# A change to a kernel

A Trainium2 kernel in raw Bass. Each change is traced through the code before it is run; then its result is given, and at the end why.

## The inputs

From the reference program:

~~~python
kernel_name = 'mk_flamingo_gated_d4_seqx_r8_97fbf6'
~~~

The reference program's inputs, by name, type and shape:

~~~text
x: float32 [2, 512, 128]
ctx_1024: float32 [2, 77, 128]
mask_1x1xSxS2_bk1: bool [1, 1, 512, 77]
mask_BxSx1_ik1: int32 [2, 512, 1]
g_xattn: float32 [4]
g_ffn: float32 [4]
L0_xattn_Wq: float32 [128, 128]
L0_xattn_Wk: float32 [128, 128]
L0_xattn_Wv: float32 [128, 128]
L0_xattn_Wp: float32 [128, 128]
L0_xattn_bp: float32 [128]
L0_xattn_lq1: float32 [4]
L0_xattn_lk1: float32 [4]
L0_xattn_lq2: float32 [4]
L0_xattn_lk2: float32 [4]
L0_xattn_subln_w: float32 [8]
L0_ffn_router_w: float32 [128, 8]
L0_ffn_w1: float32 [8, 128, 512]
L0_ffn_w2: float32 [8, 512, 128]
L1_xattn_Wq: float32 [128, 128]
L1_xattn_bq: float32 [128]
L1_xattn_Wk: float32 [128, 128]
L1_xattn_bk: float32 [128]
L1_xattn_Wv: float32 [128, 128]
L1_xattn_bv: float32 [128]
L1_xattn_Wo: float32 [128, 128]
L1_xattn_bo: float32 [128]
L1_ffn_W_r: float32 [128, 128]
L1_ffn_W_k: float32 [128, 128]
L1_ffn_W_v: float32 [128, 128]
L1_ffn_mu_r: float32 [128]
L1_ffn_mu_k: float32 [128]
L2_xattn_Wq: float32 [128, 128]
L2_xattn_bq: float32 [128]
L2_xattn_Wk: float32 [128, 128]
L2_xattn_bk: float32 [128]
L2_xattn_Wv: float32 [128, 128]
L2_xattn_bv: float32 [128]
L2_xattn_Wo: float32 [128, 128]
L2_xattn_bo: float32 [128]
L2_ffn_router_w: float32 [8, 128]
L2_ffn_router_bias: float32 [8]
L2_ffn_sw1: float32 [128, 256]
L2_ffn_sw3: float32 [128, 256]
L2_ffn_sw2: float32 [256, 128]
L2_ffn_ew1: float32 [8, 128, 128]
L2_ffn_ew2: float32 [8, 128, 128]
L3_xattn_Wq: float32 [128, 128]
L3_xattn_bq: float32 [128]
L3_xattn_Wk: float32 [128, 128]
L3_xattn_bk: float32 [128]
L3_xattn_Wv: float32 [128, 128]
L3_xattn_bv: float32 [128]
L3_xattn_Wo: float32 [128, 128]
L3_xattn_bo: float32 [128]
L3_ffn_mosa_router_w: float32 [128, 8]
L3_ffn_mosa_wqkv: float32 [128, 8, 192]
L3_ffn_mosa_wo: float32 [512, 128]
L3_ffn_dense_wqkv: float32 [128, 8, 192]
L3_ffn_dense_wo: float32 [512, 128]
~~~

## The kernel

This version passes the check below. Parts that the changes do not touch are left out, as marked.

~~~python
from contextlib import ExitStack
import numpy as np
import concourse.bass as bass
from concourse import mybir
F32 = mybir.dt.float32
I32 = mybir.dt.int32
U8 = mybir.dt.uint8
ALU = mybir.AluOpType
ACT = mybir.ActivationFunctionType
AX = mybir.AxisListType
D = 128
B = 2
T = 512
N = B * T
NT = N // 128
TB = T // 128
SK = 77
# ... lines 18 to 20 left out
EPS = 1e-5
# ... lines 22 to 24 left out
ATTN = [dict(layer=0, nsub=4, nh=8, qd=32, mrow=32, scale=0.5),
        dict(layer=2, nsub=2, nh=8, qd=64, mrow=64, scale=8 ** -0.5),
        dict(layer=3, nsub=2, nh=4, qd=64, mrow=64, scale=128 ** -0.5)]
for _c in ATTN:
    _c["rows"] = _c["nh"] * SK
# ... lines 30 to 36 left out
HP = 64
# ... lines 38 to 41 left out
for _b in range(B):
    SPARSE += [(_b, s) for s in ("gather", "angles", "turn0", "swapped", "qk", "v", "turn1", "scores", "turn2",
                                 "weights", "turn3", "sums", "out0", "out1")]
# ... lines 45 to 47 left out
def slot(u, j):
    n = 3 * (u - FIRST_SPARSE) + j
    return SLOTS[n] if 0 <= n < len(SLOTS) else (0, None)
def signals(c):
    units = B * c["nsub"]
    parts = units * len(c["chunks"])
    first = B if c["layer"] == 0 else 0
# ... lines 55 to 62 stand in the diff
def columns(*widths):
    at, out = 0, {}
    for name, w in widths:
        out[name] = (at, at + w)
        at += w
    out["_"] = at
    return out
CONST = columns(("ident", 128), ("center", 128), ("tri", 128), ("ones", 128), ("mean", 1),
                ("head8", 16), ("head8mean", 16), ("block8", 128), ("firstw", 64), ("slot0", 64),
# ... lines 72 to 78 left out
def constants():
    c = np.zeros((128, CONST["_"]), np.float32)
# ... lines 81 to 84 left out
    put("ident", np.eye(128))
# ... lines 86 to 90 left out
    put("head8mean", (p[:, None] // 8 == np.arange(16)) / 8.0)
# ... lines 92 to 105 left out
    d = np.zeros((128, CONST3["_"]), np.float32)
# ... lines 107 to 120 left out
    def minus(nh, copies):
        m = np.zeros((nh, copies, nh, SK), np.float32)
        for h in range(nh):
            m[h, :, h] = -1.0
        return m.reshape(nh, -1)
    return {"const": c, "const3": d,
            "minus0": minus(8, 8), "minus1": minus(8, 4), "minus2": minus(4, 4)}
def build(nc, A, out):
    with ExitStack() as ctx:
# ... lines 130 to 136 left out
        PS = ctx.enter_context(nc.psum_tensor("PS", [128, 8, 512], F32))
        cst = sb("cst", [128, CONST["_"]])
        cst3 = sb("cst3", [128, CONST3["_"]])
        cols = sb("cols", [128, COLS["_"]])
        rows = sb("rows", [1, ROWS["_"]])
# ... lines 142 to 164 left out
        def C(name, p=128):
            lo, hi = CONST[name]
            return cst[0:p, lo:hi]
# ... lines 168 to 176 left out
        ident = C("ident")
        sq = sb("sq", [128, B, T])
# ... lines 179 to 185 left out
        small = sb("small", [128, 16])
# ... lines 187 to 193 left out
        va8 = sb("va8", [128, B, 2, 5, 72])
        VA = [va8, va8, sb("va16", [128, B, 2, 3, 68])]
        PTB = sb("PTB", [128, 8, T])
        QA = PTB[:].rearrange("p (b s) t -> p b s t", b=B)
        mx = sb("mx", [128, B, 4, TB, 8])
        PT = sb("PT", [128, 4, T])
        OT = sb("OT", [128, B, 2, T])
# ... lines 201 to 207 stand in the diff
        rmsr = sb("rmsr", [128, B, TB, 16])
        yb = sb("yb", [128, B, T])
        keep = wmoe[:, E * F:E * F + 5 * T].rearrange("p (c t) -> p c t", c=5)
        mbias = sb("mbias", [128, TB, SK])
# ... lines 212 to 218 stand in the diff
        eo = sb("eo", [128, 2, 128])
        destb = sq[:].rearrange("p b t -> p (b t)")
        gateb = xc[:].rearrange("p b t -> p (b t)")
        kf = sb("kf", [SK, B, 128])
        vs = sb("vs", [SK, B, 128])
        kvm = sb("kvm", [128, B, 128])
        ksh = sb("ksh", [128, B, 16])
        rt = sb("rt", [128, 10, 64])
        QK = [wmoe[:, 0:4 * T].rearrange("p (j t) -> p j t", j=4),
              wmoe[:, 4 * T:8 * T].rearrange("p (j t) -> p j t", j=4), PTB[:, 4:8]]
        AVT = wmoe[:, 8 * T:16 * T].rearrange("p (b n t) -> p b n t", b=B, n=4)
        GT = [sq[:, 0, :], sq[:, 1, :], xc[:, 0, :], xc[:, 1, :]]
        xg = att[:, 0, :]
        sqk = OT[0:64, 0]
        spv = OT[0:64, 1]
        spp = att[0:64, 1, :]
# ... lines 235 to 257 left out
        lot = {name: n for n, group in enumerate(loads) for name, _ in group}
        @block.sync
        def _(sp):
            for n, group in enumerate(loads):
# ... lines 262 to 265 left out
                for name, dst in group:
                    if name == "minus0":
                        sp.wait_ge(S("pool_set"), 1)
                    shape, src = dst.shape, A[name]
# ... lines 270 to 273 left out
                    sp.dma_start(dst, src).then_inc(S(f"loaded_{n}"), 16)
# ... lines 275 to 281 left out
        class Chain:
            def __init__(self, eng, name):
                self.eng, self.name, self.n = eng, name, 0
            def __call__(self, ins):
                self.n += 1
                ins.then_inc(S(self.name), 1)
# ... lines 288 to 290 left out
        def _(pe):
            def mm(o, l, r, start=True, stop=True):
                return nc.tensor.matmul(o, l, r, start=start, stop=stop, skip_group_check=True)
            def ln_centre(i, b):
# ... lines 295 to 298 left out
                mm(PS[:, centre_bank(i, b), :], C("center"), xb[b]).then_inc(S("ln_centered"), 1)
# ... lines 300 to 304 left out
            def ln_spread(i, b):
                pe.wait_ge(S("ln_rstd"), 2 * i + b + 1)
                for t in range(TB):
                    last = nc.tensor.transpose(PS[:, 2 * b + 1, t * 128:(t + 1) * 128],
                                               rstd[:, b, t:t + 1].to_broadcast([128, 128]), ident)
# ... lines 310 to 314 left out
            def context(a, w, vbias):
                c = ATTN[a]
                nsub, qd, chunks = c["nsub"], c["qd"], c["chunks"]
                s_ = lambda n: S("at_" + n)
                arrived(pe, *(["ctx", "wa0"] if a == 0 else [f"wa{c['layer']}"]))
                for s in range(nsub):
# ... lines 321 to 332 left out
            def attention(a, i, w):
                c = ATTN[a]
                nsub, nh, qd, mr = c["nsub"], c["nh"], c["qd"], c["mrow"]
# ... lines 336 to 341 left out
                for b in range(B):
# ... lines 343 to 345 left out
                    else:
                        if b == 1:
                            pe.wait_ge(s_("v_placed"), before(a, "v_placed") + 2)
                        for s in range(nsub):
                            mm(PS[0:qd, 4 + 2 * b + s, :], w[:, 0, s * qd:(s + 1) * qd], h[b]).then_inc(s_("query"), 1)
                units = [(b, s) for b in range(B) for s in range(nsub)]
# ... lines 352 to 354 left out
                def scores(u):
                    b, s = units[u]
                    if s == 0:
                        pe.wait_ge(s_("k_built"), before(a, "k_built") + nsub * (b + 1))
                        pe.wait_ge(s_("q_placed"), before(a, "q_placed") + nsub * (b + 1))
# ... lines 360 to 367 left out
                def maxima(u):
                    b, s = units[u]
                    pe.wait_ge(s_("max_taken"), before(a, "max_taken") + TB * (u + 1))
                    if u == 0:
                        pe.wait_ge(s_("q_placed"), before(a, "q_placed") + nsub * B)
                    for name, n in cleared(u):
                        pe.wait_ge(s_(name), before(a, name) + n)
# ... lines 375 to 385 stand in the diff
                    pe.wait_ge(s_("max_placed"), before(a, "max_placed") + u + 1)
                    def pv(j):
                        g = u * nc_ + j
                        m = chunks[j][1]
# ... lines 390 to 397 stand in the diff
                        if g >= 2:
                            pe.wait_ge(s_("probs"), before(a, "probs") + g - 1)
                        mm(PS[0:m, 4 + g % 2, :], KA[a][:, b, s, c0:c0 + m],
                           QA[:, b, s, :]).then_inc(s_("shifted"), 1)
                        if j >= 1:
                            pv(j - 1)
                        if j == 2 and u + 1 < len(units):
                            maxima(u + 1)
                        elif j >= 1:
                            step()
# ... lines 408 to 464 stand in the diff
                scores(0)
                maxima(0)
# ... lines 467 to 480 stand in the diff
                pe.wait_ge(s_("y_placed"), before(a, "y_placed") + B)
            def moe():
                arrived(pe, "rw0")
                for b in range(B):
                    if b == 0:
                        ln_centre(1, 1)
# ... lines 487 to 490 left out
                    for t in range(TB):
                        n = b * TB + t
                        nc.tensor.transpose(PS[:, 4 + b, t * 128:(t + 1) * 128], h[b][:, t * 128:(t + 1) * 128], ident)
# ... lines 494 to 499 left out
                mm(PS[:, 7, 0:64], C("tri"), rt[:, 3, :], stop=False)
                mm(PS[:, 7, 0:64], C("ones"), rt[:, 4, :], start=False).then_inc(S("moe_cum"), 1)
                for t in range(NT):
                    pe.wait_ge(S("moe_G"), t + 1)
                    for k in range(2):
                        last = mm(PS[:, k, :], htok[:, t, :], G[:, t % 2, k * 512:(k + 1) * 512],
# ... lines 506 to 510 left out
                for t in range(NT):
                    last = nc.tensor.transpose(PS[:, 4 + t // 4, (t % 4) * 128:(t % 4) * 128 + 128],
                                               r8t[:, 5, t:t + 1].to_broadcast([128, 128]), ident)
                last.then_inc(S("moe_slots"), 1)
                for t in range(NT):
                    last = nc.tensor.transpose(PS[:, 6 + t // 4, (t % 4) * 128:(t % 4) * 128 + 128],
                                               r8t[:, 6, t:t + 1].to_broadcast([128, 128]), ident)
# ... lines 518 to 537 left out
                def combine(e):
                    pe.wait_ge(S("moe_eo"), e + 1)
                    pe.wait_ge(S("moe_GT"), e + 1)
                    for k in range(2):
                        last = mm(PS[:, 2 + k, :], eo[:, e % 2, :], G[:, e % 2, k * 512:(k + 1) * 512],
                                  start=(e == 0), stop=(e == E - 1))
                    last.then_inc(S("moe_combined"), 1)
# ... lines 545 to 552 left out
            def linear():
# ... lines 554 to 581 left out
                for b in range(B):
                    pe.wait_ge(S("lin_att"), b + 1)
                    mm(PS[:, 6 + b, :], wa1[:, 3, :], att[:, b, :]).then_inc(S("lin_proj"), 1)
            def rwkv():
                layernorm(3)
                arrived(pe, "wf1")
                for b in range(B):
# ... lines 589 to 591 left out
                    mm(PS[:, 5 + 2 * b, :], wf1[:, 1, :], sq[:, b, :]).then_inc(S("mix_up"), 1)
                for b in range(B):
                    pe.wait_ge(S("mix_k2"), b + 1)
                    mm(PS[:, 2 * b, :], wf1[:, 2, :], att[:, b, :]).then_inc(S("mix_v"), 1)
            def experts():
                arrived(pe, "sw13", "sw2", "ew1", "ew2")
                def ups(n):
# ... lines 599 to 605 left out
                    else:
                        e = j - 2
                        mm(PS[:, 2 + n % 2, :], ew1[:, e, :], h[b]).then_inc(S("ex_up"), 1)
                        for t in range(TB):
                            at = (b * TB + t) * 8 + e
# ... lines 611 to 637 left out
            def final_layer():
# ... lines 639 to 683 left out
                def weigh(u, k):
# ... lines 685 to 690 left out
                    at = hd // 2 * 192 + hd % 2 * 64
                    mm(PS[:, 6, k * 128:512], VD[b * TB + k][:, at:at + 128], PTB[:, g % 4, k * 128:512],
                       start=(k == 0), stop=(k == 3)).then_inc(S("d_weighed"), 1)
                def dens(p):
                    if p == NU // 2 - 1:
                        pe.wait_ge(S("d_den"), NU)
                    for t in range(TB):
                        last = mm(PS[:, 0, 2 * t:2 * t + 2], dend[:, p % 2, t * 128:(t + 1) * 128], ident[:, 0:128:64])
                    last.then_inc(S("d_dens"), 1)
                def spread(p):
                    pe.wait_ge(S("d_wide"), p + 1)
                    for t in range(TB):
                        last = nc.tensor.transpose(PS[:, 1, t * 128:(t + 1) * 128], wide[:, t * 128:(t + 1) * 128], ident)
                    last.then_inc(S("d_spread"), 1)
                def sparse(b, s):
# ... lines 706 to 711 left out
                    heads = [slice(hd * 64, hd * 64 + 64) for hd in range(8)]
# ... lines 713 to 796 left out
                for u in range(NU):
# ... lines 798 to 814 left out
                    if z == 1 and r > 0:
                        dens(r - 1)
# ... lines 817 to 821 left out
                    if z == 1 and r > 0:
                        spread(r - 1)
                    sparse(*slot(u, 2))
                pe.wait_ge(S("d_normed"), NU // 2 - 1)
                dens(NU // 2 - 1)
                spread(NU // 2 - 1)
# ... lines 828 to 837 left out
        def _(act):
            A_ = nc.scalar.activation
            def ln_squares(i, b):
                act.wait_ge(S("ln_centered"), 2 * i + b + 1)
                A_(sq[:, b, :], PS[:, centre_bank(i, b), :], ACT.Square).then_inc(S("ln_act"), 1)
# ... lines 843 to 846 left out
            def context(a, kbias, kfunc, obias):
                c = ATTN[a]
                nsub, qd = c["nsub"], c["qd"]
                s_ = lambda n: S("at_" + n)
                act.wait_ge(s_("keys"), before(a, "keys") + 1)
                if a > 0:
                    act.wait_ge(s_("k_built"), before(a, "k_built"))
                    A_(small[:, 11 + a:12 + a], PS[:, KBANK[a], 400:401], ACT.Identity, bias=V(obias))
                for s in range(nsub):
                    src = PS[0:qd, KBANK[a] + s // 2, (s % 2) * 154:(s % 2) * 154 + 154]
                    dst = kT[0:qd, s, :]
                    if a > 0:
                        last = A_(dst, src, kfunc, bias=V(kbias, qd, s))
                    else:
                        last = nc.scalar.copy(dst, src)
                last.then_inc(s_("k_placed"), 1)
            def attention(a, i, qbias):
                c = ATTN[a]
                nsub, nh, qd, mr = c["nsub"], c["nh"], c["qd"], c["mrow"]
# ... lines 866 to 870 left out
                for b in range(B):
                    for s in range(nsub):
# ... lines 873 to 876 left out
                        else:
                            act.wait_ge(s_("query"), before(a, "query") + nsub * b + s + 1)
                            A_(QA[0:qd, b, s, :], PS[0:qd, 4 + 2 * b + s, :], ACT.Identity,
                               bias=V(qbias, qd, s)).then_inc(s_("q_placed"), 1)
                units = [(b, s) for b in range(B) for s in range(nsub)]
                chunks = c["chunks"]
                def place(u):
# ... lines 884 to 892 stand in the diff
                        A_(rmsr[:, b, :, :], rms[:, b, :].rearrange("p (t n) -> p t n", t=TB),
                           ACT.Sqrt).then_inc(s_("rms_r"), 1)
                def project(b):
                    act.wait_ge(s_("projected"), before(a, "projected") + b + 1)
                    A_(yb[:, b, :], PS[:, 7, :], ACT.Identity,
                       bias=V("bp") if a == 0 else small[:, 11 + a:12 + a]).then_inc(s_("y_placed"), 1)
                todo = []
                def step():
                    if todo:
                        todo.pop(0)()
                nothing = lambda: None
                place(0)
                for u, (b, s) in enumerate(units):
                    for j, (c0, m) in enumerate(chunks):
# ... lines 907 to 910 left out
                        A_(PT[0:m, g % 4, :], PS[0:m, 4 + g % 2, :], ACT.Exp,
                           scale=c["scale"]).then_inc(s_("probs"), 1)
                        if j == 2 and u + 1 < len(units):
                            place(u + 1)
                        elif j >= 1:
                            step()
                    if len(chunks) == 3:
# ... lines 918 to 927 stand in the diff
            def moe():
                ln_squares(1, 1)
                for b in range(B):
                    act.wait_ge(S("moe_logits"), b + 1)
                    nc.scalar.copy(htok[:, b * TB:(b + 1) * TB, :],
                                   PS[:, 4 + b, :].rearrange("p (t f) -> p t f", t=TB)).then_inc(S("moe_htok"), 1)
                act.wait_ge(S("moe_diff"), 1)
                A_(rt[:, 2, :], rt[:, 1, :], ACT.Exp).then_inc(S("moe_exp"), 1)
# ... lines 936 to 943 left out
                for e in range(E):
# ... lines 945 to 947 left out
                    A_(hid[:, e % 2, :], PS[:, 4 + e % 2, :], ACT.Gelu_apprx_tanh).then_inc(S("moe_gelu"), 1)
            def linear():
# ... lines 950 to 953 left out
                for b in range(B):
                    act.wait_ge(S("lin_proj"), b + 1)
                    act.wait_ge(S("lin_att"), b + 1)
                    A_(yb[:, b, :], PS[:, 6 + b, :], ACT.Identity, bias=V("bo1")).then_inc(S("lin_y"), 1)
            def rwkv():
                layernorm(3)
                for b in range(B):
                    act.wait_ge(S("mix_up"), 2 * b + 1)
                    A_(yb[:, b, :], PS[:, 4 + 2 * b, :], ACT.Sigmoid).then_inc(S("mix_act"), 1)
                    act.wait_ge(S("mix_up"), 2 * b + 2)
                    A_(PTB[:, b, :], PS[:, 5 + 2 * b, :], ACT.Relu).then_inc(S("mix_act"), 1)
            def experts():
                ln_squares(5, 1)
                act.wait_ge(S("ex_logits"), 1)
                A_(rt[:, 0, :], PS[:, 6, 0:64], ACT.Sigmoid).then_inc(S("ex_sig"), 1)
                for n in range(20):
# ... lines 970 to 972 left out
                    A_(PTB[:, 4 + n % 4, :], PS[:, 2 + n % 2, :],
                       ACT.Silu if n < 4 else ACT.Gelu).then_inc(S("ex_act"), 1)
            def final_layer():
# ... lines 976 to 982 left out
                def router(b):
# ... lines 984 to 986 left out
                    nc.scalar.copy(htok[:, b * TB:(b + 1) * TB, :],
# ... lines 988 to 997 left out
                def sparse(b, s):
# ... lines 999 to 1007 left out
                    elif s == "swapped":
                        act.wait_ge(S("sp_product"), made(b, s))
                        A_(sps[:, 0, :], PS[64:128, 7, 0:8], ACT.Exp, scale=-1.0).then_inc(S("sp_gate"), 1)
                    elif s == "scores":
                        act.wait_ge(S("sp_diff"), b + 1)
                        A_(spp, sdiff, ACT.Exp, scale=HP ** -0.5).then_inc(S("sp_p"), 1)
# ... lines 1014 to 1028 left out
                for u in range(NU):
                    r, z = divmod(u, 2)
                    for k in range(4):
# ... lines 1032 to 1035 left out
                        A_(PTB[:, g % 4, k * 128:512], PS[:, 4 + g % 2, k * 128:512], ACT.Exp,
                           scale=HP ** -0.5).then_inc(S("d_probs"), 1)
# ... lines 1038 to 1054 left out
            A_(tg[:], V("g"), ACT.Tanh).then_inc(S("gates"), 1)
            act.wait_ge(S("lam_dots"), 2)
            A_(small[:, 2:4], small[:, 0:2], ACT.Exp).then_inc(S("gates"), 1)
# ... lines 1058 to 1066 left out
        def _(dve):
            link = Chain(dve, "dve_own")
            v = nc.vector
            def ln_eps(i, b):
                dve.wait_ge(S("ln_var"), 2 * i + b + 1)
                v.tensor_scalar(veps[:, b, :], PS[:, 2 * b + 1, 0:TB], EPS, None, ALU.add).then_inc(S("ln_veps"), 1)
# ... lines 1073 to 1081 left out
            def widen(dst, src, width):
                n = src.shape[2]
                return v.tensor_copy(dst.rearrange("p (t n w) -> p t n w", t=TB, n=n),
                                     src.unsqueeze(3).to_broadcast([128, TB, n, width]))
# ... lines 1086 to 1088 left out
            def context(a):
                c = ATTN[a]
                nh, chunks = c["nh"], c["chunks"]
                s_ = lambda n: S("at_" + n)
                vm = C("vmask8" if nh == 8 else "vmask16").rearrange("p (c f) -> p c f", f=64)
                full = [j for j, (_, m) in enumerate(chunks) if m == 128]
                for b in range(B):
                    dve.wait_ge(s_("values"), before(a, "values") + b + 1)
                    for z in range(2):
                        n = len(full)
                        v.tensor_tensor(VA[a][:, b, z, 0:n, 0:64],
# ... lines 1100 to 1102 left out
                        at = (n % 4) * 128 + z * 64
                        last = v.tensor_tensor(VA[a][0:m, b, z, n, 0:64], PS[0:m, VBANK[a][b] + n // 4, at:at + 64], vm[0:m, n, :],
                                               ALU.mult)
                    last.then_inc(s_("v_placed"), 1)
            def attention(a, i, layer):
                c = ATTN[a]
                nsub, nh, qd = c["nsub"], c["nh"], c["qd"]
# ... lines 1110 to 1114 left out
                units = [(b, s) for b in range(B) for s in range(nsub)]
                def maxima(u):
                    b, s = units[u]
                    for t in range(TB):
# ... lines 1119 to 1122 left out
                        if a == 1:
                            dst = sm[:, n % 2, :].rearrange("p (j h k) -> p j h k", j=2, k=SK)
                            for j in range(2):
                                ins = v.tensor_tensor(dst[:, j], src[:, j],
                                                      mbias[:, t, :].unsqueeze(1).to_broadcast([128, 4, SK]), ALU.add)
                            link(ins)
                            src = dst
                        v.tensor_reduce(mx[:, b, s, t, 0:nh].rearrange("p (j h) -> p j h", h=4), src, AX.X, ALU.max).then_inc(s_("max_taken"), 1)
                def take(u):
                    b, s = units[u]
                    for j, (c0, m) in enumerate(chunks):
                        if a == 1:
                            g = u * len(chunks) + j
                            dve.wait_ge(s_("probs"), before(a, "probs") + g + 1)
                            v.scalar_tensor_tensor(PT[0:m, g % 4, :], PT[0:m, g % 4, :], BIG, keep[0:m, j, :],
                                                   ALU.min, ALU.mult).then_inc(s_("p_masked"), 1)
                        if j >= 1 and not (j == 2 and u + 1 < len(units)):
                            step()
                    if len(chunks) == 3:
# ... lines 1142 to 1182 stand in the diff
                        link(v.tensor_tensor(yb[:, b, :], yb[:, b, :], mask3f[:, b * T:(b + 1) * T], ALU.mult))
                    residual(b, layer)
                todo = []
                def step():
                    if todo:
                        todo.pop(0)()
                maxima(0)
                for u, (b, s) in enumerate(units):
                    if u + 1 < len(units):
                        maxima(u + 1)
# ... lines 1193 to 1206 stand in the diff
            def first_max(vals, out_, tmp, m):
                v3 = lambda t: t.rearrange("p (t e) -> p t e", e=8)
                link(v.tensor_reduce(m, v3(vals), AX.X, ALU.max))
                link(v.tensor_tensor(v3(tmp), v3(vals), m.unsqueeze(2).to_broadcast([128, 8, 8]), ALU.is_equal))
                link(v.tensor_tensor(tmp, tmp, C("firstw"), ALU.mult))
                link(v.tensor_reduce(m, v3(tmp), AX.X, ALU.max))
                link(v.tensor_tensor(v3(out_), v3(tmp), m.unsqueeze(2).to_broadcast([128, 8, 8]), ALU.is_equal))
            v3 = lambda t: t.rearrange("p (t e) -> p t e", e=8)
            def moe():
# ... lines 1216 to 1219 left out
                link(v.tensor_reduce(r8t[:, 0, :], v3(rt[:, 0, :]), AX.X, ALU.max))
                v.tensor_tensor(v3(rt[:, 1, :]), v3(rt[:, 0, :]), r8t[:, 0, :].unsqueeze(2).to_broadcast([128, 8, 8]),
# ... lines 1222 to 1224 left out
                for t in range(1, NT):
                    ins = v.tensor_tensor(rt[:, 4, t * 8:t * 8 + 8], rt[:, 4, t * 8 - 8:t * 8], rt[:, 3, t * 8 - 8:t * 8],
                                          ALU.add)
                    if t < NT - 1:
                        link(ins)
                ins.then_inc(S("moe_prefix"), 1)
                dve.wait_ge(S("moe_exp"), 1)
                link(v.tensor_reduce(r8t[:, 7, :], v3(rt[:, 2, :]), AX.X, ALU.add))
                link(v.reciprocal(r8t[:, 6, :], r8t[:, 7, :]))
                dve.wait_ge(S("moe_cum"), 1)
                link(v.tensor_tensor(rt[:, 6, :], PS[:, 7, 0:64], rt[:, 3, :], ALU.mult))
                link(v.tensor_reduce(r8t[:, 2, :], v3(rt[:, 6, :]), AX.X, ALU.add))
                link(v.tensor_tensor(rt[:, 7, :], C("slot0"), rt[:, 3, :], ALU.mult))
                link(v.tensor_reduce(r8t[:, 3, :], v3(rt[:, 7, :]), AX.X, ALU.add))
# ... lines 1239 to 1254 left out
                for e in range(E):
                    if e >= 2:
                        dve.wait_ge(S("moe_combined"), e - 1)
                    v.tensor_scalar(G[:, e % 2, :], destb[:], C("slotid")[:, e:e + 1], None,
# ... lines 1259 to 1265 left out
            def linear():
# ... lines 1267 to 1273 left out
                v.tensor_tensor(kvm[:], PS[:, 5, 0:256].rearrange("p (b f) -> p b f", b=B),
                                C("block8").unsqueeze(1).to_broadcast([128, B, 128]), ALU.mult)
                v.tensor_tensor(ksh[:], PS[:, 5, 256:288].rearrange("p (b f) -> p b f", b=B),
                                C("head8").unsqueeze(1).to_broadcast([128, B, 16]), ALU.mult).then_inc(S("lin_kvm"), 1)
# ... lines 1278 to 1281 left out
                for b in range(B):
# ... lines 1283 to 1285 left out
                    widen(xc[:, b, :], rmsr[:, b, :, :], 8).then_inc(S("lin_rec"), 1)
                for b in range(B):
                    dve.wait_ge(S("lin_bcast"), b + 1)
                    dve.wait_ge(S("lin_numc"), b + 1)
                    v.tensor_tensor(att[:, b, :], yb[:, b, :], PS[:, 2 * b + 1, :], ALU.mult).then_inc(S("lin_att"), 1)
# ... lines 1291 to 1293 left out
            def rwkv():
# ... lines 1295 to 1301 left out
                for b in range(B):
                    dve.wait_ge(S("mix_act"), 2 * b + 2)
                    v.tensor_tensor(att[:, b, :], PTB[:, b, :], PTB[:, b, :], ALU.mult).then_inc(S("mix_k2"), 1)
# ... lines 1305 to 1342 left out
            def final_layer():
# ... lines 1344 to 1351 left out
                def maxima(u):
# ... lines 1353 to 1355 left out
                    for t in range(TB):
                        ins = v.tensor_reduce(mxd[:, u % 2, t:t + 1], PS[:, t, (3 - t) * 128:512], AX.X, ALU.max)
                    ins.then_inc(S("d_max"), 1)
                def diagonal(u, k):
# ... lines 1360 to 1362 left out
                    v.scalar_tensor_tensor(blk, blk, BIG, C("tri"), ALU.min, ALU.mult).then_inc(S("d_masked"), 1)
# ... lines 1364 to 1368 left out
                def recip(p):
                    dve.wait_ge(S("d_dens"), p + 1)
                    link(v.reciprocal(recd[:], PS[:, 0, 0:2 * TB].rearrange("p (t n) -> p t n", n=2)))
                    widen(wide, recd[:], 64).then_inc(S("d_wide"), 1)
# ... lines 1373 to 1381 left out
                def one_hots(b):
                    for t in range(TB):
                        at = t * 16 + b * 8
# ... lines 1385 to 1389 left out
                def sparse(b, s):
                    def product():
                        dve.wait_ge(S("sp_product"), made(b, s))
                    if s == "columns":
# ... lines 1394 to 1398 left out
                        for t in range(1, TB):
                            ins = v.tensor_tensor(selT[:, 1, t * 16:t * 16 + 16], selT[:, 1, t * 16 - 16:t * 16],
# ... lines 1401 to 1403 left out
                        ins.then_inc(S("sp_taken"), 1)
# ... lines 1405 to 1414 left out
                    elif s == "swapped":
                        product()
                        for j in range(2):
                            ins = v.tensor_tensor(trig[:, 2 + j, :], PS[32 * j:32 * j + 32, 7, :], trig[:, 1, :], ALU.mult)
                        ins.then_inc(S("sp_taken"), 1)
# ... lines 1420 to 1443 left out
                    elif s in ("out0", "out1"):
                        a = int(s[-1])
                        product()
                        for z in range(2):
                            ins = v.tensor_tensor(
# ... lines 1449 to 1452 left out
                        ins.then_inc(S("sp_taken"), 1)
# ... lines 1454 to 1462 left out
                first = QK[0][0:32, 0:4:2, :]
# ... lines 1464 to 1466 left out
                v.tensor_tensor(first, first, den4[:, 0:4:2, :], ALU.add).then_inc(S("d_first"), 1)
# ... lines 1468 to 1499 left out
            v.tensor_reduce(small[:, 0:1], small[:, 8:12], AX.X, ALU.add).then_inc(S("lam_dots"), 1)
            dve.wait_ge(S("lam_dots"), 1)
            link(v.tensor_tensor(small[:, 8:12], V("lq2"), V("lk2"), ALU.mult))
            v.tensor_reduce(small[:, 1:2], small[:, 8:12], AX.X, ALU.add).then_inc(S("lam_dots"), 1)
# ... lines 1504 to 1521 left out
        def _(pool):
# ... lines 1523 to 1527 left out
            def zero_queries(a):
# ... lines 1529 to 1531 left out
                g.memset(QA if a == 0 else QA[c["mrow"]:128, :, 0:c["nsub"]], 0.0).then_inc(S("at_q_zeroed"), 1)
                pool.wait_ge(S("at_q_zeroed"), a + 1)
            def build(a, b):
# ... lines 1535 to 1539 left out
                for s in range(c["nsub"]):
                    g.tensor_tensor(KA[a][0:qd, b, s, :].rearrange("p (n k) -> p n k", k=SK),
                                    kT[0:qd, s, b * SK:(b + 1) * SK].unsqueeze(1).to_broadcast([qd, c["nh"], SK]),
                                    km.unsqueeze(2).to_broadcast([qd, c["nh"], SK]), ALU.mult).then_inc(S("at_k_built"), 1)
# ... lines 1544 to 1675 left out
~~~

## The check

Each version is built for the chip and then run in the instruction-level simulator with its race detector on. The run must end, and the outputs must be finite and agree with the reference within bounds. A version can fail by a data race, a semaphore race, a deadlock, NaN or inf, wrong values, a read of memory that it has not written, or a refusal by the build. The simulator fills memory that was never written with NaN and refuses most reads of bytes that still belong to an earlier tile.

## Change 1, to the kernel above

~~~diff
--- before.py
+++ after.py
@@ -55,8 +55,7 @@
     return dict(q_zeroed=1, keys=1, k_placed=1, values=B, v_placed=B, query=B if c["layer"] == 0 else units, q_placed=units,
                 k_built=units, scores=units * TB, max_taken=units * TB, max_rows=units, max_placed=units,
                 shifted=parts, probs=parts, weighed=parts, p_masked=parts if c["layer"] == 2 else 0, o_taken=units,
-                dens=B, recs=B, rec_bcast=B * c["nsub"] // 2, normed=first, att_raw=first, att_sq=first, rms_ms=first, rms_eps=first, rms_r=first,
-                rms_wide=first, rms_bcast=first, att_done=B, projected=B, y_placed=B)
+                rms_eps=first, rms_r=first, rms_done=first, turned=B, att_done=B, projected=B, y_placed=B)
 POOL_SET = dict(ones=11, iota=12, keep=14, mask3=15, slots=19, last=24)
 def before(a, name):
     return sum(signals(c)[name] for c in ATTN[:a])
@@ -201,7 +200,6 @@
         G = OT[:].rearrange("p b z t -> p b (z t)")
         qf = OT[:, 0]
         den4 = sb("den4", [32, 4, T])
-        den = den4[0:8]
         rec = sb("rec", [128, B, TB, 32])
         att = sb("att", [128, B, T])
         rms = sb("rms", [128, B, 64])
@@ -212,7 +210,6 @@
         sm = wmoe[:, 0:4 * 308].rearrange("p (n k) -> p n k", n=2)
         pool_iota = sb("pool_iota", [128, 1024])
         htok = sb("htok", [128, NT, 128])
-        wider = htok[:].rearrange("p (z t) f -> p z (t f)", z=2)
         r8t = sb("r8t", [128, 10, 8])
         ein = PT[:, 2:4].rearrange("p a t -> p (a t)")
         hid = PT[:, 0:2]
@@ -375,11 +372,11 @@
                     for t in range(TB):
                         last = nc.tensor.transpose(PS[0:nh, 7, t * 128:(t + 1) * 128], mx[:, b, s, t, 0:nh], ident)
                     last.then_inc(s_("max_rows"), 1)
+                    in_bank[0] = u + 1
                 def cleared(u):
                     if u in (0, 1) or u <= nsub:
                         return []
-                    return {(0, 5): [("recs", 1)], (0, 6): [("rms_eps", 1)], (0, 7): [("rms_eps", 1)],
-                            (1, 3): [("recs", 1)], (2, 3): [("recs", 1)]}[a, u]
+                    return {(0, 7): [("y_placed", 1)], (1, 3): [("att_done", 1)], (2, 3): [("att_done", 1)]}.get((a, u), [])
                 def weigh(u):
                     b, s = units[u]
                     nc_ = len(chunks)
@@ -390,8 +387,10 @@
                         pe.wait_ge(s_("p_masked" if a == 1 else "probs"), before(a, "p_masked" if a == 1 else "probs") + g + 1)
                         if j == 0 and u > 0:
                             pe.wait_ge(s_("o_taken"), before(a, "o_taken") + u)
-                        last = mm(PS[0:64 + nh, 6, :], VA[a][0:m, b, s % 2, j, :], PT[0:m, g % 4, :],
-                                  start=(j == 0), stop=(j == nc_ - 1))
+                        w_ = 64 + nh
+                        for t in range(TB):
+                            last = mm(PS[:, 6, t * w_:(t + 1) * w_], PT[0:m, g % 4, t * 128:(t + 1) * 128],
+                                      VA[a][0:m, b, s % 2, j, :], start=(j == 0 and t == 0), stop=(j == nc_ - 1))
                         last.then_inc(s_("weighed"), 1)
                     for j, (c0, m) in enumerate(chunks):
                         g = u * nc_ + j
@@ -408,57 +407,28 @@
                     pv(nc_ - 1)
                     if nc_ == 3:
                         step()
-                def dens(b):
+                def turn(b):
+                    if a == 0:
+                        pe.wait_ge(s_("rms_done"), b + 1)
+                    pe.wait_ge(s_("o_taken"), before(a, "o_taken") + nsub * (b + 1))
+                    pe.wait_ge(s_("max_placed"), before(a, "max_placed") + in_bank[0])
                     if b == 1:
                         pe.wait_ge(s_("y_placed"), before(a, "y_placed") + 1)
-                    pe.wait_ge(s_("o_taken"), before(a, "o_taken") + nsub * (b + 1))
-                    pe.wait_ge(s_("max_placed"), before(a, "max_placed") + min(nsub * (b + 1) + 1, len(units)))
                     for t in range(TB):
-                        for s in range(nsub):
-                            at = t * 32 + s * nh
-                            last = nc.tensor.transpose(PS[:, 7, at:at + nh], den[0:nh, s, t * 128:(t + 1) * 128],
-                                                       ident[0:nh, 0:nh])
-                    last.then_inc(s_("dens"), 1)
-                def spread(b, z):
-                    if z == 0:
-                        pe.wait_ge(s_("recs"), before(a, "recs") + b + 1)
-                    else:
-                        pe.wait_ge(s_("normed"), before(a, "normed") + b + 1)
-                    if z == 0:
-                        pe.wait_ge(s_("max_placed"), before(a, "max_placed") + placed(b))
-                    for t in range(TB):
-                        last = nc.tensor.transpose(PS[:, 7, t * 128:(t + 1) * 128],
-                                                   wider[:, z, t * 128:(t + 1) * 128], ident)
-                    last.then_inc(s_("rec_bcast"), 1)
-                def placed(b):
-                    return min(unit[0] + 1, len(units))
-                def mean_squares(b):
-                    pe.wait_ge(s_("att_sq"), before(a, "att_sq") + b + 1)
-                    for t in range(TB):
-                        last = mm(PS[:, 7, t * 16:(t + 1) * 16], sq[:, b, t * 128:(t + 1) * 128], C("head8mean"))
-                    last.then_inc(s_("rms_ms"), 1)
-                def rms_spread(b):
-                    pe.wait_ge(s_("rms_wide"), before(a, "rms_wide") + b + 1)
-                    pe.wait_ge(s_("max_placed"), before(a, "max_placed") + placed(b))
-                    for t in range(TB):
-                        last = nc.tensor.transpose(PS[:, 7, t * 128:(t + 1) * 128],
-                                                   wider[:, 0, t * 128:(t + 1) * 128], ident)
-                    last.then_inc(s_("rms_bcast"), 1)
+                        last = nc.tensor.transpose(PS[:, 7, t * 128:(t + 1) * 128], OT[:, b, 0, t * 128:(t + 1) * 128],
+                                                   ident)
+                    last.then_inc(s_("turned"), 1)
                 def project(b):
                     pe.wait_ge(s_("att_done"), before(a, "att_done") + b + 1)
+                    pe.wait_ge(s_("max_placed"), before(a, "max_placed") + in_bank[0])
                     mm(PS[:, 7, :], w[:, 3, :], att[:, b, :]).then_inc(s_("projected"), 1)
                 def ending(b):
-                    yield lambda: dens(b)
-                    yield lambda: spread(b, 0)
-                    if a == 0:
-                        yield lambda: spread(b, 1)
-                        yield lambda: mean_squares(b)
-                        if b == 0:
-                            for _ in range(3):
-                                yield lambda: None
-                        yield lambda: rms_spread(b)
+                    if a == 0 and b == 0:
+                        for _ in range(4):
+                            yield lambda: None
+                    yield lambda: turn(b)
                     yield lambda: project(b)
-                todo, unit = [], [0]
+                todo, in_bank = [], [0]
                 def step():
                     if todo:
                         todo.pop(0)()
@@ -467,14 +437,15 @@
                 for u in range(len(units)):
                     if u + 1 < len(units):
                         scores(u + 1)
-                    unit[0] = u + 1
                     weigh(u)
                     if units[u][1] == nsub - 1:
                         todo += ending(units[u][0])
                 ln_centre(i + 1, 0)
-                step()
+                if a > 0:
+                    step()
                 ln_variance(i + 1, 0)
-                step()
+                if a > 0:
+                    step()
                 ln_spread(i + 1, 0)
                 while todo:
                     step()
@@ -884,9 +855,6 @@
                     b, s = units[u]
                     act.wait_ge(s_("max_rows"), before(a, "max_rows") + u + 1)
                     nc.scalar.copy(QA[mr:mr + nh, b, s, :], PS[0:nh, 7, :]).then_inc(s_("max_placed"), 1)
-                def square(b):
-                    act.wait_ge(s_("att_raw"), before(a, "att_raw") + b + 1)
-                    A_(sq[:, b, :], att[:, b, :], ACT.Square).then_inc(s_("att_sq"), 1)
                 def root(b):
                     if b == 1:
                         act.wait_ge(s_("rms_eps"), 2)
@@ -918,10 +886,10 @@
                         step()
                     if s == nsub - 1:
                         if a == 0:
-                            todo += [nothing, nothing, lambda b=b: square(b), lambda b=b: root(b)]
-                            todo += [nothing] * (4 if b == 0 else 1) + [lambda b=b: project(b)]
+                            todo += [nothing] * 5 if b == 0 else [lambda: root(1)]
                         else:
-                            todo += [nothing, nothing, lambda b=b: project(b)]
+                            todo += [nothing]
+                        todo += [lambda b=b: project(b)]
                 ln_squares(i + 1, 0)
                 while todo:
                     step()
@@ -1142,41 +1110,38 @@
                         step()
                     dve.wait_ge(s_("weighed"), before(a, "weighed") + len(chunks) * (u + 1))
                     z = s % 2
-                    v.tensor_copy(OT[64 * z:64 * z + 64, b, s // 2, :], PS[0:64, 6, :])
-                    v.tensor_copy(den[0:nh, s, :], PS[64:64 + nh, 6, :]).then_inc(s_("o_taken"), 1)
-                def reciprocals(b):
-                    dve.wait_ge(s_("dens"), before(a, "dens") + b + 1)
-                    link(v.reciprocal(rec[:, b, :, 0:nsub * nh],
-                                      PS[:, 7, 0:128].rearrange("p (t n) -> p t n", t=TB)[:, :, 0:nsub * nh]))
-                    for z in range(nsub // 2):
-                        ins = widen(wider[:, z, :], rec[:, b, :, 2 * z * nh:2 * (z + 1) * nh], 64 // nh)
-                    ins.then_inc(s_("recs"), 1)
-                def normalise(b):
-                    dve.wait_ge(s_("rec_bcast"), before(a, "rec_bcast") + nsub // 2 * b + 1)
+                    o = PS[:, 6, 0:TB * (64 + nh)].rearrange("p (t n) -> p t n", t=TB)
+                    heads = lambda t: t.rearrange("p t (n f) -> p t n f", n=nh)
+                    link(v.reciprocal(rec[:, b, :, 0:nh], o[:, :, 64:64 + nh]))
+                    share = rec[:, b, :, 0:nh].unsqueeze(3).to_broadcast([128, TB, nh, 64 // nh])
+                    dst = OT[:, b, 0, :].rearrange("p (t f) -> p t f", t=TB)[:, :, 64 * z:64 * z + 64]
+                    if s < 2:
+                        v.tensor_tensor(heads(dst), heads(o[:, :, 0:64]), share, ALU.mult).then_inc(s_("o_taken"), 1)
+                    else:
+                        second = OT[:, b, 1, 0:TB * 64].rearrange("p (t f) -> p t f", t=TB)
+                        link(v.tensor_tensor(heads(second), heads(o[:, :, 0:64]), share, ALU.mult))
+                        v.scalar_tensor_tensor(dst, second, small[:, 4:5], dst, ALU.mult, ALU.add).then_inc(s_("o_taken"), 1)
+                def mean_squares(b):
+                    dve.wait_ge(s_("o_taken"), nsub * (b + 1))
+                    link(v.tensor_tensor(OT[:, b, 1, :], OT[:, b, 0, :], OT[:, b, 0, :], ALU.mult))
+                    link(v.tensor_reduce(rms[:, b, :], OT[:, b, 1, :].rearrange("p (n f) -> p n f", f=8), AX.X, ALU.add))
+                    ins = v.tensor_scalar(rms[:, b, :], rms[:, b, :], 1.0 / 8.0, EPS, ALU.mult, ALU.add)
+                    if b == 1:
+                        link(ins)
+                        ins = v.reciprocal(rms[:, b, :], rms[:, b, :])
+                    ins.then_inc(s_("rms_eps"), 1)
+                def scale(b):
+                    dve.wait_ge(s_("rms_r"), b + 1)
+                    sums = OT[:, b, 0, :].rearrange("p (n f) -> p n f", f=8)
+                    v.tensor_tensor(sums, sums, rmsr[:, b, :, :].rearrange("p t n -> p (t n)").unsqueeze(2)
+                                    .to_broadcast([128, 64, 8]), ALU.mult).then_inc(s_("rms_done"), 1)
+                def place(b):
+                    dve.wait_ge(s_("turned"), before(a, "turned") + b + 1)
                     if a == 0:
-                        v.tensor_tensor(OT[:, b, 0, :], OT[:, b, 0, :], PS[:, 7, :], ALU.mult).then_inc(s_("normed"), 1)
-                        dve.wait_ge(s_("normed"), before(a, "normed") + b + 1)
+                        ins = v.tensor_scalar(att[:, b, :], PS[:, 7, :], small[:, 5:6], None, ALU.mult)
                     else:
-                        v.tensor_tensor(att[:, b, :], OT[:, b, 0, :], PS[:, 7, :], ALU.mult).then_inc(s_("att_done"), 1)
-                def combine(b):
-                    dve.wait_ge(s_("rec_bcast"), before(a, "rec_bcast") + 2 * b + 2)
-                    link(v.tensor_tensor(OT[:, b, 1, :], OT[:, b, 1, :], PS[:, 7, :], ALU.mult))
-                    v.scalar_tensor_tensor(att[:, b, :], OT[:, b, 1, :], small[:, 4:5], OT[:, b, 0, :],
-                                           ALU.mult, ALU.add).then_inc(s_("att_raw"), 1)
-                def root(b):
-                    dve.wait_ge(s_("rms_ms"), before(a, "rms_ms") + b + 1)
-                    if b == 0:
-                        v.tensor_scalar(rms[:, b, :], PS[:, 7, 0:64], EPS, None, ALU.add).then_inc(s_("rms_eps"), 1)
-                    else:
-                        link(v.tensor_scalar(rms[:, b, :], PS[:, 7, 0:64], EPS, None, ALU.add))
-                        v.reciprocal(rms[:, b, :], rms[:, b, :]).then_inc(s_("rms_eps"), 1)
-                def repeat(b):
-                    dve.wait_ge(s_("rms_r"), before(a, "rms_r") + b + 1)
-                    widen(wider[:, 0, :], rmsr[:, b, :, :], 8).then_inc(s_("rms_wide"), 1)
-                def scale(b):
-                    dve.wait_ge(s_("rms_bcast"), before(a, "rms_bcast") + b + 1)
-                    v.scalar_tensor_tensor(att[:, b, :], att[:, b, :], small[:, 5:6], PS[:, 7, :], ALU.mult,
-                                           ALU.mult).then_inc(s_("att_done"), 1)
+                        ins = v.tensor_copy(att[:, b, :], PS[:, 7, :])
+                    ins.then_inc(s_("att_done"), 1)
                 def add(b):
                     dve.wait_ge(s_("y_placed"), before(a, "y_placed") + b + 1)
                     if a == 2:
@@ -1193,14 +1158,15 @@
                     take(u)
                     if s == nsub - 1:
                         if a == 0:
-                            idle = [lambda b: None] * 2 if b == 0 else []
-                            todo += [lambda f=f, b=b: f(b) for f in
-                                     [reciprocals, normalise, combine, root] + idle + [repeat, scale, add]]
-                        else:
-                            todo += [lambda f=f, b=b: f(b) for f in (reciprocals, normalise, add)]
-                step()
+                            mean_squares(b)
+                            todo += [lambda: None] * 3 if b == 0 else []
+                            todo += [lambda b=b: scale(b)]
+                        todo += [lambda b=b: place(b), lambda b=b: add(b)]
+                if a > 0:
+                    step()
                 ln_eps(i + 1, 0)
-                step()
+                if a > 0:
+                    step()
                 ln_scale(i + 1, 0)
                 while todo:
                     step()
~~~

### Trace

1. The hunks in order.
 - `signals` drops `dens`, `recs`, `rec_bcast`, `normed`, `att_raw`, `att_sq`, `rms_ms`, `rms_wide`, `rms_bcast`; it adds `rms_done`, `turned`.
 - `den` and `wider` (views of `den4`, `htok`) go.
 - TensorE: `in_bank`; `cleared`; `pv` now writes `PS[:, 6, t*w_:(t+1)*w_]` with `PT` stationary; `turn` and `project` share bank 7; the two steps between `ln_centre`, `ln_variance` and `ln_spread` run only for `a > 0`.
 - ScalarE: `square` goes and the `todo` lists shrink.
 - VectorE: `take` normalises from bank 6 into `OT` through `rec`; new `mean_squares`, `scale`, `place`; new `todo`.

2. `pv` shapes. Stationary `PT[0:m, g % 4, t*128:(t+1)*128]` is [m,128] and moving `VA[a][0:m, b, s % 2, j, :]` is [m,72] for `va8` and [m,68] for `va16`. `w_ = 64 + nh` is 72, 72, 68, so both agree. Four blocks end at column 288 or 272, inside a 512-column bank. The output puts tokens on partitions.

3. Do four interleaved groups in one bank spoil one another? `start=(j == 0 and t == 0)` is set once per unit. As the Trainium skill's PSUM page states, `first_mm` clears the whole bank on the quadrants written, here all four; t=1..3 at j=0 then find clear bits and overwrite, and j=1.. accumulate. The columns are disjoint. A start on every t would have broken this; the printed flag does not.

4. Bank 6 reuse. `if j == 0 and u > 0: pe.wait_ge(s_("o_taken"), ... + u)` precedes the first write of unit u. On VectorE, `link(v.reciprocal(...))` and the next `tensor_tensor` read bank 6, and `o_taken` comes on that product, or on the later `scalar_tensor_tensor` behind a `link`. `weighed` sits on the t=3 matmul, and matmuls complete in program order by the TensorE page, so `PT` slots are freed correctly.

5. Do `rec`, `dst` and `second` race across units? Unit u's VectorE work waits for `weighed` of u, whose matmuls waited for `o_taken` >= u, so every earlier unit's last VectorE instruction is complete. For s=2, `dst` was written at s=0, two units back. Within a unit `link` orders `rec` and `second`.

6. Operand rules. `heads(...)` and `share` have three free dims (t, n, f); the Trainium skill speaks of three 3-D patterns for `tensor_tensor`, with channels counted separately. Each has at most one PSUM input: `o` with `share` in SBUF, or `second` with `dst` both in SBUF at partition 0. Reciprocal shapes are [128,4,nh] on both sides. In these hunks all writes to PSUM are TensorE's.

7. Arithmetic. `dst` column 64z+f is feature 64z+f, matching the old partition 64z+f. For s>=2, `second * small[:,4:5] + dst` is the old `combine`. `small[:, 4:5]` is now indexed by token, so is it equal on all partitions? Its dots are reductions over four columns, the second of `V("lq2")` and `V("lk2")`; scale 0.5 fits a head dim of 4, so one lambda repeated over partitions is the natural reading. The loading lines are left out. `small[:, 5:6]` is applied in `place` after the turn, on features as before. `mean_squares` sums groups of 8, times 1/8, plus `EPS`; index t*16+n fits `rmsr`.

8. Layer 0, TensorE. After `weigh(3)`, todo is four empty steps, `turn(0)`, `project(0)`. Five chunks give steps at j=1,3,4. `weigh(4)` spends three; `weigh(5)` spends the fourth at j=1, does `maxima(6)` at j=2 (in_bank 7), `turn(0)` at j=3, `project(0)` at j=4. `turn(0)` waits `max_placed` 7, so ScalarE has read bank 7. `project(0)` waits `att_done` 1, so VectorE has read it. `maxima(7)` in `weigh(6)` waits `y_placed` 1. Maxima 5 and 6 meet only earlier maxima, already placed by `weigh`'s own wait.

9. Layer 0, the other queues. VectorE after `take(3)`: `mean_squares(0)`, then `take(4)` uses three empty steps, `take(5)` runs `scale(0)`, `place(0)`, `add(0)`. ScalarE: `[nothing] * 5` then `project(0)`: unit 4 uses three, unit 5 j=1 and j=3 two, j=4 projects. Cycle check: `turn(0)` needs `scale(0)`, which needs `rms_r` 1; `place(0)` needs `turned`; `project(0)` needs `att_done`; ScalarE's `project(0)` needs `projected`, and its exp of j=4 precedes it with `shifted` already issued; `add(0)` needs `y_placed`. VectorE's `maxima(6)` ran before `take(5)`. No cycle appears.

10. Who raises `rms_r` for b=0? The printed ScalarE `root` acts only under `if b == 1`, so batch 0 is served by left-out code that read `rms` in the same [128,64] layout and waited on something unseen. `rms_eps` still rises once per batch. ScalarE's second increment follows `rms_eps` 2, which VectorE raises after having waited `rms_r` 1, so a wait for 1 cannot be met by the wrong one.

11. Layer 0, the tail. TensorE: `ln_centre`, `ln_variance`, `ln_spread`, `turn(1)`, `project(1)`. VectorE: `mean_squares(1)`, `ln_eps`, `ln_scale`, `scale(1)`, `place(1)`, `add(1)`. ScalarE: `ln_squares`, `root(1)`, `project(1)`. `ln_centre` needs batch 0's residual, done in `take(5)`. The old `project(1)` also lay behind `ln_spread` while ScalarE drained its list first, so `ln_rstd` cannot have depended on ScalarE work after that list. `turn(1)` needs `rms_done` 2, after `ln_scale`. The chain runs forward.

12. Layer 2 (a=1), four units. `weigh(2)`: j=1 `turn(0)` (in_bank 3), j=2 `maxima(3)` behind `att_done` 1, j=3 `project(0)` behind `max_placed` 4. VectorE `take(2)`: masks chunks 0 and 1, then `place(0)`; masks 2 and 3, then `add(0)`. `turn(0)` comes after `pv(0)`, needing only mask 0; `project(0)` after `pv(2)`, needing mask 2, before `add(0)`. ScalarE: empty step at j=1, `place(3)` at j=2, `project(0)` after exp 3. This closes, with bank 7 always read before it is rewritten.

13. Layer 3 (a=2), three chunks. `turn(0)` at j=1, `maxima(3)` at j=2, `project(0)` after `pv(2)`; VectorE takes `place(0)` at j=1 and `add(0)` in the extra step; ScalarE `project(0)` in its extra step after `place(3)`. The tail for a>0: `turn(1)` between centre and variance, `project(1)` before spread; VectorE `place(1)`, `ln_eps`, `add(1)`. `turn(1)` waits `y_placed` 1 and all `o_taken`.

14. Aliases and removed waits. `OT` is also `G` and `qf`; TensorE now reads `OT`, but `place(1)` waits for `turned` before VectorE goes on, so its later rewrites are ordered. `sq` and `htok` lose users only. No printed line still uses `den`, `wider` or a dropped signal.

15. Weighing. No fault was found. The riskiest new access is the bank-7 sharing among `maxima`, `turn` and `project`, closed by `max_placed ... + in_bank[0]`, `att_done` and the new `cleared` entries; next is the single start in bank 6, closed by `start=(j == 0 and t == 0)`. Residual risk lies in left-out code for `rms_r` and the lambda. The forecast is a pass.

Verdict before the run: it passes the check (chance of passing: 86 in 100).

### Result

The version passed the check.

## Why change 1 passed

A near version produced NaN or inf:

~~~text
NonfiniteError: rec has 3072 nonfinite elements, 9.375%
~~~

From that version to this one:

~~~diff
--- before.py
+++ after.py
@@ -373,4 +373,5 @@
                         last = nc.tensor.transpose(PS[0:nh, 7, t * 128:(t + 1) * 128], mx[:, b, s, t, 0:nh], ident)
                     last.then_inc(s_("max_rows"), 1)
+                    in_bank[0] = u + 1
                 def cleared(u):
                     if u in (0, 1) or u <= nsub:
@@ -390,5 +391,5 @@
                         for t in range(TB):
                             last = mm(PS[:, 6, t * w_:(t + 1) * w_], PT[0:m, g % 4, t * 128:(t + 1) * 128],
-                                      VA[a][0:m, b, s % 2, j, :], start=(j == 0), stop=(j == nc_ - 1))
+                                      VA[a][0:m, b, s % 2, j, :], start=(j == 0 and t == 0), stop=(j == nc_ - 1))
                         last.then_inc(s_("weighed"), 1)
                     for j, (c0, m) in enumerate(chunks):
@@ -407,11 +408,9 @@
                     if nc_ == 3:
                         step()
-                def placed(b):
-                    return min(unit[0] + 1, len(units))
                 def turn(b):
                     if a == 0:
                         pe.wait_ge(s_("rms_done"), b + 1)
                     pe.wait_ge(s_("o_taken"), before(a, "o_taken") + nsub * (b + 1))
-                    pe.wait_ge(s_("max_placed"), before(a, "max_placed") + placed(b))
+                    pe.wait_ge(s_("max_placed"), before(a, "max_placed") + in_bank[0])
                     if b == 1:
                         pe.wait_ge(s_("y_placed"), before(a, "y_placed") + 1)
@@ -422,4 +421,5 @@
                 def project(b):
                     pe.wait_ge(s_("att_done"), before(a, "att_done") + b + 1)
+                    pe.wait_ge(s_("max_placed"), before(a, "max_placed") + in_bank[0])
                     mm(PS[:, 7, :], w[:, 3, :], att[:, b, :]).then_inc(s_("projected"), 1)
                 def ending(b):
@@ -429,5 +429,5 @@
                     yield lambda: turn(b)
                     yield lambda: project(b)
-                todo, unit = [], [0]
+                todo, in_bank = [], [0]
                 def step():
                     if todo:
@@ -438,5 +438,4 @@
                     if u + 1 < len(units):
                         scores(u + 1)
-                    unit[0] = u + 1
                     weigh(u)
                     if units[u][1] == nsub - 1:
~~~

The riskiest line is the accumulation in bank 6: four token blocks of one unit share it, and `start=(j == 0 and t == 0)` clears it once. The PSUM page gives the rule: a `first_mm` matmul clears the written bits of the whole 2 KiB bank on the quadrants written, not the data. With 128 output partitions that is all four quadrants. Blocks t=1 to 3 then meet clear bits and overwrite at j=0; from j=1 every block adds.

The near version had `start=(j == 0)`. Each later block's start cleared the bits of the blocks before it, so at j=1 blocks t=0, 1 and 2 overwrote their chunk-0 sums and only t=3 kept them. `SK` is 77, so head 0's rows all lie in the first chunk of 128. Its denominator column was left at zero in those three blocks, and `v.reciprocal(rec[:, b, :, 0:nh], o[:, :, 64:64 + nh])` returned inf, which fits the message naming `rec`.

The count fits too. The product reads `rec` through `share`, which in layer 0 is a view of 128·4·8·8 = 32768 elements. Head 0 in three of the four blocks, repeated over `64 // nh` = 8 columns, makes 128·3·8 = 3072 of them, which is 9.375%.

On a chip. No chip run of this version is shown, and a pass in the simulator leaves that open.

The trace in hindsight. Step 3 decided it: it showed one clear per unit and said "A start on every t would have broken this", which the near run bears out. The widths 288 and 272 recount, as do the step schedules of layers 0, 2 and 3. Steps 7 and 10 leaned on left-out lines: that `small[:, 4:5]` is equal on every partition now that it meets tokens, and that batch 0's `rms_r` is raised. The pass settles both for these inputs. Step 11 inferred the order around `ln_rstd` from the old tail, and the run ended.

To carry over. When one matmul output is split into column blocks of a single PSUM bank and accumulated over an outer loop, check that only the first matmul issued into that bank and its quadrants carries start, not the first of each block.
